# A change to a kernel

A Trainium2 kernel in raw Bass. Each change is traced through the code before it is run; then its result is given, and at the end why.

## The inputs

From the reference program:

~~~python
kernel_name = 'mk_xattn_ffn_d1_seqx_r2_7a6f9c'
~~~

The reference program's inputs, by name, type and shape:

~~~text
x: float32 [8, 1024, 512]
ctx_2048: float32 [8, 1601, 1024]
mask_BxS2_if0: int32 [8, 1601]
L0_xattn_W_in: float32 [512, 512]
L0_xattn_b_in: float32 [512]
L0_xattn_g_res: float32 [512]
L0_xattn_g_init: float32 [1024]
L0_ffn_Wq: float32 [512, 512]
L0_ffn_Wk: float32 [512, 512]
L0_ffn_Wv: float32 [512, 512]
L0_ffn_Wqa: float32 [512, 64]
L0_ffn_Wqb: float32 [64, 512]
L0_ffn_Wka: float32 [512, 64]
L0_ffn_Wkb: float32 [64, 512]
L0_ffn_Wg1a: float32 [512, 16]
L0_ffn_Wg1b: float32 [16, 512]
L0_ffn_bg1: float32 [512]
L0_ffn_Wg2a: float32 [512, 16]
L0_ffn_Wg2b: float32 [16, 512]
L0_ffn_bg2: float32 [512]
L0_ffn_We: float32 [512, 4]
L0_ffn_Wga: float32 [512, 64]
L0_ffn_Wgb: float32 [64, 512]
L0_ffn_norm_w: float32 [64]
L0_ffn_Wo: float32 [512, 512]
~~~

## The kernel

This version passes the check below. Parts that the changes do not touch are left out, as marked.

~~~python
import math
from contextlib import ExitStack
import concourse.bass as bass
from concourse import mybir
ALU = mybir.AluOpType
ACT = mybir.ActivationFunctionType
AX = mybir.AxisListType
F32 = mybir.dt.float32
BF16 = mybir.dt.bfloat16
I32 = mybir.dt.int32
LOOP_FROM, UNROLL = 4, 2
P = 128
D = 512
KC = D // P
H, DK = 8, 64
PAIRS = H // 2
NE = 4
SLOTS = 1 + NE
LORA, GLR = 64, 16
LN_EPS = 1e-5
RMS_EPS = 1e-5
NORMALIZER = 16.0
SCALE = DK ** -0.5
LOGP = -0.001
B_COEF = math.exp(LOGP)
SMALL = 5 + 5 + 5 + 2
LN_A = math.log(-math.expm1(LOGP))
def xattn_ffn(nc, x, ctx_in, lens, w_in, b_in, g_res, g_init, wq, wk, wv, wqa, wqb, wka, wkb,
              wg1a, wg1b, bg1, wg2a, wg2b, bg2, we, wga, wgb, norm_w, wo, out):
    B, S, _ = x.shape
    PLEN, DG = ctx_in.shape[1], ctx_in.shape[2]
    TB = S // P
    NT = B * TB
    LC = -(-PLEN // P)
    LCF = PLEN // P
    TAIL = PLEN - LCF * P
    NCOL = B * LC
# ... lines 38 to 41 left out
    with stack:
        def sb(name, shape, dt=F32):
            return stack.enter_context(nc.sbuf_tensor(name, shape, dt))
        def sem(name):
            return stack.enter_context(nc.semaphore(name))
        bank = [stack.enter_context(nc.psum_tensor(f"bank{i}", [P, D], F32)) for i in range(8)]
# ... lines 48 to 51 left out
        ones_b = sb("ones_b", [P, P], BF16)
        cum_mat = sb("cum_mat", [P, P])
        half_z = sb("half_z", [P, 2])
        sel_e = sb("sel_e", [NE, NE, P], BF16)
        rank = sb("rank", [P, NE])
        minus_half = sb("minus_half", [P, H])
        row_no = sb("row_no", [P, 1])
# ... lines 59 to 115 left out
        l_rank = sb("l_rank", [P, NE])
        l_best = sb("l_best", [P, 1])
        onehot = sb("onehot", [P, NE])
        fac = sb("fac", [P, 1])
        fac_q = sb("fac_q", [P, 1])
        onehot_t = sb("onehot_t", [NE, P], BF16)
        mask2 = sb("mask2", [P, 2, P])
        cum_mat2 = sb("cum_mat2", [P, P])
        z2_half = sb("z2_half", [P, 2, NE])
        mask_row = sb("mask_row", [P, NE, P])
        q1 = sb("q1", [P, D])
        k1 = sb("k1", [P, D])
        q2 = sb("q2", [P, D])
        v = sb("v", [P, 2, D])
        v_e = sb("v_e", [P, NE, D])
# ... lines 131 to 145 left out
        kt1 = sb("kt1", [P, 2, D])
        kt2 = sb("kt2", [P, 2, D])
        q1_t = sb("q1_t", [P, PAIRS, P])
        k1_t = sb("k1_t", [P, PAIRS, P])
        q2_t = sb("q2_t", [P, PAIRS, P])
        k2_t = sb("k2_t", [P, PAIRS, P])
        q2_te = sb("q2_te", [P, NE, PAIRS, P])
        att1 = sb("att1", [P, 2, PAIRS, P])
        att2 = sb("att2", [P, 2, PAIRS, P])
        state = sb("state", [P, PAIRS, SLOTS, DK])
        o = sb("o", [P, D])
        o_sq = sb("o_sq", [P, D])
        o_ss = sb("o_ss", [P, H])
        o_var = sb("o_var", [P, H])
# ... lines 160 to 162 left out
        res = sb("res", [P, 2, D])
        lens_i = lens_rows[0:NCOL, :]
        lens_i32 = lens_i
        lens_f = q2_te[0:NCOL, 0, 1, :]
        lens_t = q2_te[:, 0, 2, 0:NCOL]
        totals = q2_te[:, 0, 3, 0:NCOL].rearrange("p (b c) -> p b c", b=B)
        offs = q2_te[:, 1, 0, 0:NCOL].rearrange("p (b c) -> p b c", b=B)
        ends = q2_te[:, 1, 1, 0:NCOL].rearrange("p (b c) -> p b c", b=B)
        wrapped = q2_te[:, 1, 2, 0:NCOL]
        hi_no = q2_te[:, 1, 3, 0:NCOL]
        w_in_rows = ctx[:, :, :].rearrange("p a n -> p (a n)").rearrange("p (c n) -> p c n", c=KC)
        lo_no = q2_te[:, 2, 0, 0:NCOL]
        thr = q2_te[:, 2, 1, 0:TB + 1]
        col_no = q2_te[:, 2, 2, :]
        row_start = q2_te[:, 2, 3, 0:NT].rearrange("p (b t) -> p b t", b=B)
        before = q2_te[:, 3, 0, 0:NT].rearrange("p (b t) -> p b t", b=B)
        tile_tot = q2_te[:, 3, 1, 0:NT].rearrange("p (b t) -> p b t", b=B)
        row_first = q2_te[:, 3, 2, 0:NT].rearrange("p (b t) -> p b t", b=B)
        reached = v_e[:, 0:2, :].bitcast(BF16).rearrange("p a n -> p (a n)")[:, 0:NCOL * (TB + 1)]\
            .rearrange("p (c j) -> p c j", j=TB + 1)
        hi_hot = v_e[:, 2:4, :].bitcast(BF16).rearrange("p a n -> p (a n)")[:, 0:NCOL * TB]\
# ... lines 184 to 187 left out
        s = {n: sem(n) for n in """
# ... lines 189 to 195 left out
            q1_made k1_made v_made q1_copied k1_copied v_copied
            q2_made k2_made q2_copied k2_maxed k2_subbed k2_exped k2_summed k2_reced k2_faced
            g_normed sig_made silu_made
            hot_turned hot_t_made same_made same_used z2_made masks_made masks_copied
            gt1_made gt2_made dec_made gt1_exped gt2_exped dec_exped dec_kept
            qt1_made qt2_made k2d_made kt1_made kt2_made
            q1_turned k1_turned q2_turned k2_turned q1_t_made k1_t_made q2_t_made k2_t_made q2_te_made
            a1_made a2_made a1e_masked a1o_masked a2e_masked a2o_masked att_summed state_first o_made oe_copied o_copied o_sq_made kv0_made kv1_made kvd_made kv0_added kv1_added
            state_added state_made o_summed o_var_made o_rs_made o_gated_made o_n_made
            o_turned o_t_made y_made res_made
            """.split()}
# ... lines 207 to 214 left out
        def moved(eng, semaphores, tile, par):
            if not isinstance(tile, int) or tile >= 0:
                eng.wait_ge(semaphores[par], (tile - par) * 8 + 16)
        def at(eng, semaphore, tile):
            if isinstance(tile, int):
                if tile < 0:
                    return
                tile = min(tile, NT - 1)
            eng.wait_ge(semaphore, tile + 1)
        def heads(a):
            return a.rearrange("p (h d) -> p h d", h=H)
        def over_heads(col):
            return col.unsqueeze(2).to_broadcast([P, H, DK])
        def run(eng, step):
            for i in range(LOOP_FROM):
                step(i, i % UNROLL)
            with eng.Fori(LOOP_FROM, NT, UNROLL) as i:
                for u in range(UNROLL):
                    step(i + u, u)
            for i in range(NT, NT + 2):
                step(i, i % UNROLL)
        def live(tile):
            return not isinstance(tile, int) or 0 <= tile < NT
        block = stack.enter_context(nc.Block())
        @block.sync
        def _(sp):
            sp.wait_ge(s["consts_made"], 1)
            for b in range(B):
                sp.dma_start(lens_i[b * LCF:(b + 1) * LCF, :],
                             lens[b, 0:LCF * P].rearrange("(c k) -> c k", k=P)).then_inc(s["lens_in"], 16)
            sp.dma_start(lens_i[B * LCF:NCOL, 0:TAIL], lens[:, LCF * P:PLEN]).then_inc(s["lens_in"], 16)
            for dst, src in ((w_in_rows, w_in), (wq_s, wq), (wk_s, wk), (wv_s, wv), (wo_s, wo)):
                sp.dma_start(dst[:, :, :], src.rearrange("(c p) n -> p c n", p=P)).then_inc(s["weights_in"], 16)
            def load_x(t, par):
                at(sp, s["xb_made"], t - 2)
                at(sp, s["xhat_made"], t - 2)
                sp.dma_start(xs[:, par, :], x_rows[bass.ds(t * P, P), :]).then_inc(x_in[par], 16)
            def load_ctx(t, par):
                at(sp, s["dep_made"], t - 2)
                at(sp, s["ctx_sq"], t - 2)
                row = sp.value_load(first_row[0:1, bass.ds(t, 1)], min_val=0, max_val=B * PLEN - P)
                sp.dma_start(ctx[:, par, :], ctx_rows[bass.ds(row, P), :]).then_inc(ctx_loaded[par], 16)
            load_x(0, 0)
            sp.wait_ge(s["tables_ready"], 1)
            sp.wait_ge(s["w_in_turned"], 1)
            def step(i, u):
                if live(i):
                    load_ctx(i, u)
                if isinstance(i, int):
                    if i + 1 < NT:
                        load_x(i + 1, 1 - u)
                else:
                    load_x(i + 1, 1 - u)
                if live(i - 2):
                    at(sp, s["res_made"], i - 2)
                    sp.dma_start(out_rows[bass.ds((i - 2) * P, P), :], res[:, u, :]).then_inc(res_out[u], 16)
            for i in range(LOOP_FROM):
                step(i, i % 2)
            with sp.Fori(LOOP_FROM, NT - 2, 2) as i:
                for u in range(2):
                    step(i + u, u)
            for i in range(NT - 2, NT + 2):
                step(i, i % 2)
            for par in range(2):
                moved(sp, res_out, NT - 2 + par, par)
        @block.gpsimd
        def _(pool):
# ... lines 282 to 285 left out
            g.memset(ident[:, :], 0.0)
            g.memset(cum_mat[:, :], 0.0)
            g.memset(half_z[:, :], -1.0 / NORMALIZER)
            g.memset(sel_e[:, :, :], 0.0)
            g.memset(minus_half[:, :], -0.5)
            g.memset(last_row[:, :], 0.0)
            g.memset(bias_rows[:, :], 0.0)
# ... lines 293 to 308 left out
            def then(ins):
                nonlocal done
                done += 1
                ins.then_inc(s["consts_selected"], 1)
                pool.wait_ge(s["consts_selected"], done)
# ... lines 314 to 322 left out
                            fill=-1.0 / NORMALIZER, base=64, pattern=[[-1, P]], channel_multiplier=1))
            then(g.memset(half_z[64:P, 0:1], 0.0))
            then(g.memset(half_z[0:64, 1:2], 0.0))
            then(g.affine_select(out=sel_e[:, :, :], in_=sel_e[:, :, :], compare_op=ALU.not_equal, fill=1.0, base=0,
                            pattern=[[-1, NE], [0, P]], channel_multiplier=1))
            then(g.affine_select(out=last_row[:, :], in_=last_row[:, :], compare_op=ALU.not_equal, fill=1.0,
                            base=-(P - 1), pattern=[[0, 1]], channel_multiplier=1))
            then(g.affine_select(out=bias_rows[:, :], in_=bias_rows[:, :], compare_op=ALU.not_equal, fill=1.0,
# ... lines 331 to 368 left out
                    g.tensor_tensor(o_rs[:, :], o_var[:, :], minus_half[:, :], ALU.pow).then_inc(s["o_rs_made"], 1)
# ... lines 370 to 399 left out
        def _(act):
# ... lines 401 to 416 left out
            def step(i, u):
# ... lines 418 to 460 left out
                    at(act, s["silu_made"], b - 1)
                    sc.activation(sig[:, :], gate_l[:, 2, :], ACT.Exp, scale=-1.0).then_inc(s["sig_made"], 1)
                if live(c):
                    at(act, s["o_made"], c)
                    at(act, s["o_n_made"], c - 1)
                    oh = heads(o[:, :]).rearrange("p (a two) d -> p a two d", two=2)
                    sc.copy(oh[:, :, 0, :], bank[6][:, 0:PAIRS * DK].rearrange("p (a d) -> p a d", a=PAIRS)).then_inc(s["oe_copied"], 1)
                    sc.copy(oh[:, :, 1, :], bank[7][:, 0:PAIRS * DK].rearrange("p (a d) -> p a d", a=PAIRS)).then_inc(s["o_copied"], 1)
                    at(act, s["oe_copied"], c)
                    at(act, s["o_copied"], c)
                    at(act, s["o_summed"], c - 1)
                    sc.activation(o_sq[:, :], o[:, :], ACT.Square).then_inc(s["o_sq_made"], 1)
                if live(b):
                    at(act, s["gt1_made"], b)
                    at(act, s["q1_turned"], b - 1)
# ... lines 476 to 489 left out
                    for j in range(2):
                        last = sc.activation(dv[:, :, j, 1:SLOTS],
                                      bank[2][:, 8:8 + 2 * PAIRS * NE].rearrange("p (a j s) -> p a j s", a=PAIRS, j=2)[:, :, j, :],
                                      ACT.Exp)
                    last.then_inc(s["dec_exped"], 1)
                if live(a):
                    at(act, s["dep_made"], a)
                    at(act, s["dep_scaled"], a - 2)
                    sc.copy(depool[:, pa, :], bank[5][:, :]).then_inc(s["dep_copied"], 1)
                if live(b):
                    at(act, s["v_made"], b)
# ... lines 501 to 503 left out
                    for e in range(NE):
                        last = sc.mul(v_e[:, e, :], bank[3][:, :], onehot[:, e:e + 1])
                    last.then_inc(s["v_copied"], 1)
                    at(act, s["masks_made"], b)
                    at(act, s["q2_te_made"], b - 1)
                    sc.copy(mask_row[:, :, :], bank[4][:, :].rearrange("p (e t) -> p e t", e=NE)).then_inc(s["masks_copied"], 1)
                if live(c):
                    at(act, s["o_turned"], c)
                    at(act, s["y_made"], c - 1)
                    sc.copy(o_t[:, :, :], bank[6][:, :].rearrange("p (c t) -> p c t", c=KC)).then_inc(s["o_t_made"], 1)
                if live(b):
# ... lines 515 to 517 left out
                    at(act, s["k1_turned"], b)
                    sc.copy(k1_t[:, :, :], bank[4][:, :].rearrange("p (a t) -> p a t", a=PAIRS)).then_inc(s["k1_t_made"], 1)
                    at(act, s["q2_turned"], b)
                    at(act, s["q2_te_made"], b - 1)
                    sc.copy(q2_t[:, :, :], bank[5][:, :].rearrange("p (a t) -> p a t", a=PAIRS)).then_inc(s["q2_t_made"], 1)
                if live(a):
                    at(act, s["xn_turned"], a)
# ... lines 525 to 531 left out
        def _(pe):
            te = nc.tensor
            mm = te.matmul
            pe.wait_ge(s["consts_selected"], 13)
            pe.wait_ge(s["lens_float"], 1)
            te.transpose(bank[0][:, 0:NCOL], lens_f, ident[0:NCOL, 0:NCOL]).then_inc(s["lens_turned"], 1)
            pe.wait_ge(s["lens_turned"], 2)
            mm(bank[1][:, 0:NCOL], triu[:, :], lens_t, start=True, stop=True)
# ... lines 540 to 556 left out
            def rows(j):
                return slice(DK * j, DK * j + DK)
            def turn(bk, src):
                for k in range(KC):
                    last = te.transpose(bank[bk][:, k * P:(k + 1) * P], src[:, k * P:(k + 1) * P], ident[:, :])
                return last
            def product(bk, lhs_t, w):
                for k in range(KC):
                    last = mm(bank[bk][:, :], lhs_t[:, k, :], w[:, k, :], start=(k == 0), stop=(k == KC - 1))
                return last
            def step(i, u):
                a, b, c = i, i - 1, i - 2
                pa, pb, pc = u, 1 - u, u
                def attention(kt, qt, bk, made):
                    for pr in range(PAIRS):
                        for j in range(2):
                            last = mm(bank[bk + j][:, pr * P:(pr + 1) * P], kt[rows(j), pr, :], qt[rows(j), pr, :],
                                      start=True, stop=True)
                    last.then_inc(made, 1)
# ... lines 576 to 602 left out
                if live(b):
# ... lines 604 to 624 left out
                    mm(bank[1][:, :], low[96:96 + GLR + 1, P:2 * P], w_up[96:96 + GLR + 1, 1, :],
                       start=True, stop=True).then_inc(z_made[1], 1)
                if live(c):
                    at(pe, s["a2o_masked"], c)
                    at(pe, s["q1_copied"], c + 1)
                    at(pe, s["q2_te_made"], c)
                    at(pe, s["state_first"], c)
                    for pr in range(PAIRS):
                        for slot in range(SLOTS):
                            for j in range(2):
                                q = q1_t[rows(j), pr, :] if slot == 0 else q2_te[rows(j), slot - 1, pr, :]
                                mm(bank[6 + j][:, pr * DK:(pr + 1) * DK], q, state[rows(j), pr, slot, :],
                                   start=(slot == 0 and pr == 0), stop=False, skip_group_check=True)
                    pe.wait_ge(s["att_summed"], 2 * (c + 1))
                    for j in range(2):
                        for pr in range(PAIRS):
                            hd = slice((2 * pr + j) * DK, (2 * pr + j + 1) * DK)
                            last = mm(bank[6 + j][:, pr * DK:(pr + 1) * DK], att1[:, j, pr, :], v[:, pc, hd],
                                      start=False, stop=True, skip_group_check=True)
                    last.then_inc(s["o_made"], 1)
                    at(pe, s["q2_copied"], c + 1)
                    for bk, prs, made in ((4, (0, 1), s["kv0_made"]), (5, (2, 3), s["kv1_made"])):
                        if bk == 5:
                            at(pe, s["k2_subbed"], c + 1)
                        for n, pr in enumerate(prs):
                            for j in range(2):
                                hd = slice((2 * pr + j) * DK, (2 * pr + j + 1) * DK)
                                last = mm(bank[bk][rows(j), n * NE * DK:(n + 1) * NE * DK], kt2[:, pc, hd],
                                          v_e[:, :, hd], start=True, stop=True)
                        last.then_inc(made, 1)
                    at(pe, s["oe_copied"], c)
                    for pr in range(PAIRS):
                        for j in range(2):
                            hd = slice((2 * pr + j) * DK, (2 * pr + j + 1) * DK)
                            last = mm(bank[6][rows(j), pr * DK:(pr + 1) * DK], kt1[:, pc, hd], v[:, pc, hd],
                                      start=True, stop=True)
                    last.then_inc(s["kvd_made"], 1)
                if live(b):
                    at(pe, l_made[0], b)
                    mm(bank[0][:, :], cum_mat[:, :], gate_l[:, 0, :], start=True, stop=True).then_inc(s["gt1_made"], 1)
                    at(pe, l_made[1], b)
                    mm(bank[1][:, :], cum_mat2[:, :], gate_l[:, 1, :], start=True, stop=True).then_inc(s["gt2_made"], 1)
                    at(pe, l_made[2], b)
                    at(pe, s["g_normed"], b)
                    for pr in range(PAIRS):
                        mm(bank[2][:, 2 * pr:2 * pr + 2], gate_l[:, 0, pr * P:(pr + 1) * P], half_z[:, :],
                           start=True, stop=True)
                        last = mm(bank[2][:, 8 + 8 * pr:16 + 8 * pr], gate_l[:, 1, pr * P:(pr + 1) * P],
                                  z2_half[:, :, :].rearrange("p j e -> p (j e)"), start=True, stop=True)
                    last.then_inc(s["dec_made"], 1)
                if live(a):
                    at(pe, s["dep_w_made"], a)
                    at(pe, s["kv1_added"], a - 2)
                    at(pe, s["dep_copied"], a - 1)
                    mm(bank[5][:, :], w_depool[:, :], ctx[:, pa, 0:D], start=True, stop=False)
                    mm(bank[5][:, :], w_carry[96:P, :], depool[96:P, 1 - pa, :], start=False, stop=True,
                       tile_position=(96, 0)).then_inc(s["dep_made"], 1)
                if live(b):
                    at(pe, s["k1_copied"], b)
                    product(3, xn_t[:, pb], wv_s).then_inc(s["v_made"], 1)
                if live(a):
                    at(pe, s["o_copied"], a - 2)
                    at(pe, s["xhat_t_made"], a)
                    if not live(c):
                        at(pe, s["q1_copied"], a - 1)
                    product(7, xhat_t, w_in_s).then_inc(s["w_made"], 1)
                if live(b):
                    at(pe, s["kv0_added"], b - 1)
                    at(pe, s["q2_copied"], b)
                    for e in range(NE):
                        last = mm(bank[4][:, e * P:(e + 1) * P], sel_e[:, e, :], onehot_t[:, :], start=True, stop=True)
                    last.then_inc(s["masks_made"], 1)
                if live(c):
                    at(pe, s["o_n_made"], c)
                    at(pe, s["state_added"], c)
                    turn(6, o_n).then_inc(s["o_turned"], 1)
                if live(b):
                    at(pe, s["qt1_made"], b)
                    at(pe, s["v_copied"], b)
                    turn(3, e1p).then_inc(s["q1_turned"], 1)
                    at(pe, s["kt1_made"], b)
                    at(pe, s["masks_copied"], b)
                    turn(4, kt1[:, pb]).then_inc(s["k1_turned"], 1)
                if live(c):
                    at(pe, s["o_t_made"], c)
                    at(pe, s["dec_exped"], c + 1)
                    product(2, o_t, wo_s).then_inc(s["y_made"], 1)
                if live(b):
                    at(pe, s["qt2_made"], b)
                    at(pe, s["dep_copied"], b + 1)
                    turn(5, e2p).then_inc(s["q2_turned"], 1)
                if live(a):
                    at(pe, s["xn_made"], a)
                    at(pe, s["gt2_exped"], a - 1)
# ... lines 719 to 725 left out
        def _(dve):
            ve = nc.vector
            n = 0
            def then(ins):
                nonlocal n
                n += 1
                ins.then_inc(s["prologue_step"], 1)
                dve.wait_ge(s["prologue_step"], n)
# ... lines 734 to 739 left out
            def by_batch(ap):
                return ap[:, 0:B * LCF].rearrange("p (b c) -> p b c", b=B), ap[:, B * LCF:NCOL].unsqueeze(2)
# ... lines 742 to 771 left out
            ve.tensor_copy(first_row[:, :], row_first[0:1].rearrange("p b t -> p (b t)")).then_inc(s["tables_ready"], 1)
            then(ve.tensor_scalar(started[:, 0:NT], flat_before, 1.0, None, ALU.min))
            then(ve.tensor_scalar(unstarted[:, 0:NT], started[:, 0:NT], -1.0, 1.0, ALU.mult, ALU.add))
            dve.wait_ge(s["consts_selected"], 13)
            ve.memset(onehot[:, :], 0.0).then_inc(s["tables_ready"], 1)
            dve.wait_ge(s["small_in"], 16 * SMALL)
            ve.tensor_scalar(g_init_s[:, :], g_init_s[:, :], B_COEF, None, ALU.mult)
# ... lines 779 to 782 left out
            def step(i, u):
# ... lines 784 to 829 left out
                if live(b):
                    at(dve, s["l_best_made"], b)
                    at(dve, s["v_copied"], b - 1)
                    at(dve, s["hot_turned"], b - 1)
                    ve.tensor_scalar(onehot[:, :], l_rank[:, :], l_best[:, 0:1], None, ALU.is_equal).then_inc(s["onehot_made"], 1)
                if live(a):
                    at(dve, s["cum_made"], a)
                    at(dve, s["carry_made"], a - 1)
# ... lines 838 to 854 left out
                if live(b):
                    at(dve, s["l_exp_made"], b)
                    at(dve, s["kt2_made"], b - 1)
                    ve.reciprocal(fac[:, :], l_sum[:, :]).then_inc(s["fac_made"], 1)
                    at(dve, s["hot_turned"], b)
                    at(dve, s["masks_made"], b - 1)
                    ve.tensor_copy(onehot_t[:, :], bank[1][0:NE, P:2 * P]).then_inc(s["hot_t_made"], 1)
                    at(dve, s["fac_made"], b)
                    at(dve, s["q2_copied"], b - 1)
                    ve.tensor_scalar(fac_q[:, :], fac[:, :], SCALE, None, ALU.mult).then_inc(s["facq_made"], 1)
                    for j in (0, 2):
                        at(dve, z_made[j], b)
                        at(dve, (s["dec_made"], s["dec_made"], s["sig_made"])[j], b - 1)
                        ve.tensor_scalar(gate_l[:, j, :], bank[j][:, :], -1.0, 40.0, ALU.mult, ALU.min).then_inc(z_min[j], 1)
                if live(c):
                    at(dve, s["q2_t_made"], c)
                    at(dve, s["masks_copied"], c)
                    at(dve, s["o_made"], c - 1)
                    for e in range(NE):
                        last = ve.tensor_tensor(q2_te[:, e, :, :], q2_t[:, :, :],
                                                mask_row[:, e, :].unsqueeze(1).to_broadcast([P, PAIRS, P]), ALU.mult)
                    last.then_inc(s["q2_te_made"], 1)
                if live(b):
                    at(dve, s["same_made"], b)
                    at(dve, s["a2o_masked"], b - 2)
                    at(dve, s["gt2_made"], b - 1)
                    ve.tensor_tensor(mask2[:, pb, :], bank[1][:, 2 * P:3 * P], triu[:, :], ALU.mult)
                    ve.tensor_tensor(cum_mat2[:, :], bank[1][:, 2 * P:3 * P], cum_mat[:, :], ALU.mult).then_inc(s["same_used"], 1)
# ... lines 883 to 894 left out
                if live(b):
# ... lines 896 to 917 left out
                    at(dve, s["kt2_made"], b - 1)
                    ve.tensor_scalar(k2_fac[:, :], k2_rec[:, :], fac[:, 0:1], None, ALU.mult).then_inc(s["k2_faced"], 1)
                if live(c):
                    at(dve, s["o_made"], c)
                    at(dve, s["kv0_made"], c)
                    part = state[:, 0:2, 1:SLOTS, :]
                    ve.tensor_tensor(part, part, bank[4][:, :].rearrange("p (a e d) -> p a e d", a=2, e=NE),
                                     ALU.add).then_inc(s["kv0_added"], 1)
                    at(dve, s["o_sq_made"], c)
                    at(dve, s["o_var_made"], c - 1)
                    ve.tensor_reduce(o_ss[:, :], heads(o_sq[:, :]), AX.X, ALU.add).then_inc(s["o_summed"], 1)
                    at(dve, s["kv1_made"], c)
                    part = state[:, 2:4, 1:SLOTS, :]
                    ve.tensor_tensor(part, part, bank[5][:, :].rearrange("p (a e d) -> p a e d", a=2, e=NE),
                                     ALU.add).then_inc(s["kv1_added"], 1)
                    at(dve, s["o_summed"], c)
                    at(dve, s["o_rs_made"], c - 1)
                    ve.tensor_scalar(o_var[:, :], o_ss[:, :], 1.0 / DK, LN_EPS, ALU.mult, ALU.add).then_inc(s["o_var_made"], 1)
                    at(dve, s["kvd_made"], c)
                    part = state[:, :, 0, :]
                    ve.tensor_tensor(part, part, bank[6][:, 0:PAIRS * DK].rearrange("p (a d) -> p a d", a=PAIRS),
                                     ALU.add).then_inc(s["state_added"], 1)
                if live(b):
                    at(dve, s["gt1_exped"], b)
                    at(dve, s["q1_copied"], b)
# ... lines 943 to 949 left out
                    ve.tensor_scalar(dec_first[:, pb, :, :], dec[:, pb, 0, :, :], keep[:, bass.ds(b, 1)], None,
                                     ALU.mult).then_inc(s["dec_kept"], 1)
                if live(c):
                    at(dve, s["o_gated_made"], c)
                    at(dve, s["o_rs_made"], c)
                    at(dve, s["o_turned"], c - 1)
                    ve.tensor_tensor(heads(o_n[:, :]), heads(o[:, :]), over_heads(o_rs[:, :]),
# ... lines 957 to 987 left out
_INS = ['x', 'ctx_2048', 'mask_BxS2_if0', 'L0_xattn_W_in', 'L0_xattn_b_in', 'L0_xattn_g_res', 'L0_xattn_g_init',
# ... lines 989 to 991 left out
def kernel(**inputs):
# ... lines 993 to 997 left out
    for name in _INS:
        a = np.ascontiguousarray(inputs[name])
        arrays[f"in_{name}"] = a
        args.append(nc.dram_tensor(f"in_{name}", a.shape, mybir.dt.from_np(a.dtype), kind="ExternalInput").ap())
    out = nc.dram_tensor("out", inputs["x"].shape, F32, kind="ExternalOutput").ap()
# ... lines 1003 to 1006 left out
~~~

## The check

Each version is built for the chip and then run in the instruction-level simulator with its race detector on. The run must end, and the outputs must be finite and agree with the reference within bounds. A version can fail by a data race, a semaphore race, a deadlock, NaN or inf, wrong values, a read of memory that it has not written, or a refusal by the build. The simulator fills memory that was never written with NaN and refuses most reads of bytes that still belong to an earlier tile.

## Change 1, to the kernel above

~~~diff
--- before.py
+++ after.py
@@ -23,6 +23,7 @@
 SCALE = DK ** -0.5
 LOGP = -0.001
 B_COEF = math.exp(LOGP)
+SELECTED = 12
 SMALL = 5 + 5 + 5 + 2
 LN_A = math.log(-math.expm1(LOGP))
 def xattn_ffn(nc, x, ctx_in, lens, w_in, b_in, g_res, g_init, wq, wk, wv, wqa, wqb, wka, wkb,
@@ -52,7 +53,6 @@
         ones_b = sb("ones_b", [P, P], BF16)
         cum_mat = sb("cum_mat", [P, P])
         half_z = sb("half_z", [P, 2])
-        sel_e = sb("sel_e", [NE, NE, P], BF16)
         rank = sb("rank", [P, NE])
         minus_half = sb("minus_half", [P, H])
         row_no = sb("row_no", [P, 1])
@@ -116,13 +116,13 @@
         l_rank = sb("l_rank", [P, NE])
         l_best = sb("l_best", [P, 1])
         onehot = sb("onehot", [P, NE])
+        onehot_late = sb("onehot_late", [P, 2, NE])
         fac = sb("fac", [P, 1])
         fac_q = sb("fac_q", [P, 1])
         onehot_t = sb("onehot_t", [NE, P], BF16)
         mask2 = sb("mask2", [P, 2, P])
         cum_mat2 = sb("cum_mat2", [P, P])
         z2_half = sb("z2_half", [P, 2, NE])
-        mask_row = sb("mask_row", [P, NE, P])
         q1 = sb("q1", [P, D])
         k1 = sb("k1", [P, D])
         q2 = sb("q2", [P, D])
@@ -149,7 +149,7 @@
         k1_t = sb("k1_t", [P, PAIRS, P])
         q2_t = sb("q2_t", [P, PAIRS, P])
         k2_t = sb("k2_t", [P, PAIRS, P])
-        q2_te = sb("q2_te", [P, NE, PAIRS, P])
+        scratch = sb("scratch", [P, 4, 4, P])
         att1 = sb("att1", [P, 2, PAIRS, P])
         att2 = sb("att2", [P, 2, PAIRS, P])
         state = sb("state", [P, PAIRS, SLOTS, DK])
@@ -163,21 +163,21 @@
         res = sb("res", [P, 2, D])
         lens_i = lens_rows[0:NCOL, :]
         lens_i32 = lens_i
-        lens_f = q2_te[0:NCOL, 0, 1, :]
-        lens_t = q2_te[:, 0, 2, 0:NCOL]
-        totals = q2_te[:, 0, 3, 0:NCOL].rearrange("p (b c) -> p b c", b=B)
-        offs = q2_te[:, 1, 0, 0:NCOL].rearrange("p (b c) -> p b c", b=B)
-        ends = q2_te[:, 1, 1, 0:NCOL].rearrange("p (b c) -> p b c", b=B)
-        wrapped = q2_te[:, 1, 2, 0:NCOL]
-        hi_no = q2_te[:, 1, 3, 0:NCOL]
+        lens_f = scratch[0:NCOL, 0, 1, :]
+        lens_t = scratch[:, 0, 2, 0:NCOL]
+        totals = scratch[:, 0, 3, 0:NCOL].rearrange("p (b c) -> p b c", b=B)
+        offs = scratch[:, 1, 0, 0:NCOL].rearrange("p (b c) -> p b c", b=B)
+        ends = scratch[:, 1, 1, 0:NCOL].rearrange("p (b c) -> p b c", b=B)
+        wrapped = scratch[:, 1, 2, 0:NCOL]
+        hi_no = scratch[:, 1, 3, 0:NCOL]
         w_in_rows = ctx[:, :, :].rearrange("p a n -> p (a n)").rearrange("p (c n) -> p c n", c=KC)
-        lo_no = q2_te[:, 2, 0, 0:NCOL]
-        thr = q2_te[:, 2, 1, 0:TB + 1]
-        col_no = q2_te[:, 2, 2, :]
-        row_start = q2_te[:, 2, 3, 0:NT].rearrange("p (b t) -> p b t", b=B)
-        before = q2_te[:, 3, 0, 0:NT].rearrange("p (b t) -> p b t", b=B)
-        tile_tot = q2_te[:, 3, 1, 0:NT].rearrange("p (b t) -> p b t", b=B)
-        row_first = q2_te[:, 3, 2, 0:NT].rearrange("p (b t) -> p b t", b=B)
+        lo_no = scratch[:, 2, 0, 0:NCOL]
+        thr = scratch[:, 2, 1, 0:TB + 1]
+        col_no = scratch[:, 2, 2, :]
+        row_start = scratch[:, 2, 3, 0:NT].rearrange("p (b t) -> p b t", b=B)
+        before = scratch[:, 3, 0, 0:NT].rearrange("p (b t) -> p b t", b=B)
+        tile_tot = scratch[:, 3, 1, 0:NT].rearrange("p (b t) -> p b t", b=B)
+        row_first = scratch[:, 3, 2, 0:NT].rearrange("p (b t) -> p b t", b=B)
         reached = v_e[:, 0:2, :].bitcast(BF16).rearrange("p a n -> p (a n)")[:, 0:NCOL * (TB + 1)]\
             .rearrange("p (c j) -> p c j", j=TB + 1)
         hi_hot = v_e[:, 2:4, :].bitcast(BF16).rearrange("p a n -> p (a n)")[:, 0:NCOL * TB]\
@@ -196,11 +196,11 @@
             q1_made k1_made v_made q1_copied k1_copied v_copied
             q2_made k2_made q2_copied k2_maxed k2_subbed k2_exped k2_summed k2_reced k2_faced
             g_normed sig_made silu_made
-            hot_turned hot_t_made same_made same_used z2_made masks_made masks_copied
+            hot_turned hot_t_made same_made same_used z2_made
             gt1_made gt2_made dec_made gt1_exped gt2_exped dec_exped dec_kept
             qt1_made qt2_made k2d_made kt1_made kt2_made
-            q1_turned k1_turned q2_turned k2_turned q1_t_made k1_t_made q2_t_made k2_t_made q2_te_made
-            a1_made a2_made a1e_masked a1o_masked a2e_masked a2o_masked att_summed state_first o_made oe_copied o_copied o_sq_made kv0_made kv1_made kvd_made kv0_added kv1_added
+            q1_turned k1_turned q2_turned k2_turned q1_t_made k1_t_made q2_t_made k2_t_made
+            a1_made a2_made a1e_masked a1o_masked a2e_masked a2o_masked att_summed state_first o_base_made o_base_copied o_half_made o_made o_sum o_sq_made kv0_made kv1_made kvd_made kv0_added kv1_added
             state_added state_made o_summed o_var_made o_rs_made o_gated_made o_n_made
             o_turned o_t_made y_made res_made
             """.split()}
@@ -221,6 +221,8 @@
                     return
                 tile = min(tile, NT - 1)
             eng.wait_ge(semaphore, tile + 1)
+        def summed(eng, tile, part=NE):
+            eng.wait_ge(s["o_sum"], NE * tile + part)
         def heads(a):
             return a.rearrange("p (h d) -> p h d", h=H)
         def over_heads(col):
@@ -257,13 +259,10 @@
             load_x(0, 0)
             sp.wait_ge(s["tables_ready"], 1)
             sp.wait_ge(s["w_in_turned"], 1)
+            load_ctx(0, 0)
             def step(i, u):
-                if live(i):
-                    load_ctx(i, u)
-                if isinstance(i, int):
-                    if i + 1 < NT:
-                        load_x(i + 1, 1 - u)
-                else:
+                if not isinstance(i, int) or i + 1 < NT:
+                    load_ctx(i + 1, 1 - u)
                     load_x(i + 1, 1 - u)
                 if live(i - 2):
                     at(sp, s["res_made"], i - 2)
@@ -286,7 +285,6 @@
             g.memset(ident[:, :], 0.0)
             g.memset(cum_mat[:, :], 0.0)
             g.memset(half_z[:, :], -1.0 / NORMALIZER)
-            g.memset(sel_e[:, :, :], 0.0)
             g.memset(minus_half[:, :], -0.5)
             g.memset(last_row[:, :], 0.0)
             g.memset(bias_rows[:, :], 0.0)
@@ -323,8 +321,6 @@
                             fill=-1.0 / NORMALIZER, base=64, pattern=[[-1, P]], channel_multiplier=1))
             then(g.memset(half_z[64:P, 0:1], 0.0))
             then(g.memset(half_z[0:64, 1:2], 0.0))
-            then(g.affine_select(out=sel_e[:, :, :], in_=sel_e[:, :, :], compare_op=ALU.not_equal, fill=1.0, base=0,
-                            pattern=[[-1, NE], [0, P]], channel_multiplier=1))
             then(g.affine_select(out=last_row[:, :], in_=last_row[:, :], compare_op=ALU.not_equal, fill=1.0,
                             base=-(P - 1), pattern=[[0, 1]], channel_multiplier=1))
             then(g.affine_select(out=bias_rows[:, :], in_=bias_rows[:, :], compare_op=ALU.not_equal, fill=1.0,
@@ -461,15 +457,9 @@
                     at(act, s["silu_made"], b - 1)
                     sc.activation(sig[:, :], gate_l[:, 2, :], ACT.Exp, scale=-1.0).then_inc(s["sig_made"], 1)
                 if live(c):
-                    at(act, s["o_made"], c)
+                    at(act, s["o_base_made"], c)
                     at(act, s["o_n_made"], c - 1)
-                    oh = heads(o[:, :]).rearrange("p (a two) d -> p a two d", two=2)
-                    sc.copy(oh[:, :, 0, :], bank[6][:, 0:PAIRS * DK].rearrange("p (a d) -> p a d", a=PAIRS)).then_inc(s["oe_copied"], 1)
-                    sc.copy(oh[:, :, 1, :], bank[7][:, 0:PAIRS * DK].rearrange("p (a d) -> p a d", a=PAIRS)).then_inc(s["o_copied"], 1)
-                    at(act, s["oe_copied"], c)
-                    at(act, s["o_copied"], c)
-                    at(act, s["o_summed"], c - 1)
-                    sc.activation(o_sq[:, :], o[:, :], ACT.Square).then_inc(s["o_sq_made"], 1)
+                    sc.copy(o[:, :], bank[6][:, :]).then_inc(s["o_base_copied"], 1)
                 if live(b):
                     at(act, s["gt1_made"], b)
                     at(act, s["q1_turned"], b - 1)
@@ -492,6 +482,10 @@
                                       bank[2][:, 8:8 + 2 * PAIRS * NE].rearrange("p (a j s) -> p a j s", a=PAIRS, j=2)[:, :, j, :],
                                       ACT.Exp)
                     last.then_inc(s["dec_exped"], 1)
+                if live(c):
+                    summed(act, c)
+                    at(act, s["o_summed"], c - 1)
+                    sc.activation(o_sq[:, :], o[:, :], ACT.Square).then_inc(s["o_sq_made"], 1)
                 if live(a):
                     at(act, s["dep_made"], a)
                     at(act, s["dep_scaled"], a - 2)
@@ -504,9 +498,6 @@
                     for e in range(NE):
                         last = sc.mul(v_e[:, e, :], bank[3][:, :], onehot[:, e:e + 1])
                     last.then_inc(s["v_copied"], 1)
-                    at(act, s["masks_made"], b)
-                    at(act, s["q2_te_made"], b - 1)
-                    sc.copy(mask_row[:, :, :], bank[4][:, :].rearrange("p (e t) -> p e t", e=NE)).then_inc(s["masks_copied"], 1)
                 if live(c):
                     at(act, s["o_turned"], c)
                     at(act, s["y_made"], c - 1)
@@ -518,7 +509,6 @@
                     at(act, s["k1_turned"], b)
                     sc.copy(k1_t[:, :, :], bank[4][:, :].rearrange("p (a t) -> p a t", a=PAIRS)).then_inc(s["k1_t_made"], 1)
                     at(act, s["q2_turned"], b)
-                    at(act, s["q2_te_made"], b - 1)
                     sc.copy(q2_t[:, :, :], bank[5][:, :].rearrange("p (a t) -> p a t", a=PAIRS)).then_inc(s["q2_t_made"], 1)
                 if live(a):
                     at(act, s["xn_turned"], a)
@@ -532,7 +522,7 @@
         def _(pe):
             te = nc.tensor
             mm = te.matmul
-            pe.wait_ge(s["consts_selected"], 13)
+            pe.wait_ge(s["consts_selected"], SELECTED)
             pe.wait_ge(s["lens_float"], 1)
             te.transpose(bank[0][:, 0:NCOL], lens_f, ident[0:NCOL, 0:NCOL]).then_inc(s["lens_turned"], 1)
             pe.wait_ge(s["lens_turned"], 2)
@@ -626,39 +616,33 @@
                        start=True, stop=True).then_inc(z_made[1], 1)
                 if live(c):
                     at(pe, s["a2o_masked"], c)
-                    at(pe, s["q1_copied"], c + 1)
-                    at(pe, s["q2_te_made"], c)
                     at(pe, s["state_first"], c)
-                    for pr in range(PAIRS):
-                        for slot in range(SLOTS):
-                            for j in range(2):
-                                q = q1_t[rows(j), pr, :] if slot == 0 else q2_te[rows(j), slot - 1, pr, :]
-                                mm(bank[6 + j][:, pr * DK:(pr + 1) * DK], q, state[rows(j), pr, slot, :],
-                                   start=(slot == 0 and pr == 0), stop=False, skip_group_check=True)
-                    pe.wait_ge(s["att_summed"], 2 * (c + 1))
-                    for j in range(2):
+                    def dense(j):
                         for pr in range(PAIRS):
                             hd = slice((2 * pr + j) * DK, (2 * pr + j + 1) * DK)
-                            last = mm(bank[6 + j][:, pr * DK:(pr + 1) * DK], att1[:, j, pr, :], v[:, pc, hd],
-                                      start=False, stop=True, skip_group_check=True)
-                    last.then_inc(s["o_made"], 1)
-                    at(pe, s["q2_copied"], c + 1)
-                    for bk, prs, made in ((4, (0, 1), s["kv0_made"]), (5, (2, 3), s["kv1_made"])):
-                        if bk == 5:
+                            last = mm(bank[6][:, hd], q1_t[rows(j), pr, :], state[rows(j), pr, 0, :],
+                               start=(j == 0 and pr == 0), stop=(j == 1), skip_group_check=True)
+                        return last
+                    dense(0)
+                    for j in range(2):
+                        pe.wait_ge(s["att_summed"], 2 * c + 1 + j)
+                        for pr in range(PAIRS):
+                            hd = slice((2 * pr + j) * DK, (2 * pr + j + 1) * DK)
+                            mm(bank[6][:, hd], att1[:, j, pr, :], v[:, pc, hd],
+                               start=False, stop=(j == 0), skip_group_check=True)
+                    dense(1).then_inc(s["o_base_made"], 1)
+                    at(pe, s["q1_copied"], c + 1)
+                    at(pe, s["k1_copied"], c + 1)
+                    for half, banks in ((0, (7, 3)), (1, (4, 5))):
+                        if half == 1:
+                            at(pe, s["q2_copied"], c + 1)
                             at(pe, s["k2_subbed"], c + 1)
-                        for n, pr in enumerate(prs):
+                        for n in range(2):
                             for j in range(2):
-                                hd = slice((2 * pr + j) * DK, (2 * pr + j + 1) * DK)
-                                last = mm(bank[bk][rows(j), n * NE * DK:(n + 1) * NE * DK], kt2[:, pc, hd],
-                                          v_e[:, :, hd], start=True, stop=True)
-                        last.then_inc(made, 1)
-                    at(pe, s["oe_copied"], c)
-                    for pr in range(PAIRS):
-                        for j in range(2):
-                            hd = slice((2 * pr + j) * DK, (2 * pr + j + 1) * DK)
-                            last = mm(bank[6][rows(j), pr * DK:(pr + 1) * DK], kt1[:, pc, hd], v[:, pc, hd],
-                                      start=True, stop=True)
-                    last.then_inc(s["kvd_made"], 1)
+                                pr = 2 * half + n
+                                last = mm(bank[banks[j]][:, n * NE * DK:(n + 1) * NE * DK], q2_t[rows(j), pr, :],
+                                          state[rows(j), pr, 1:SLOTS, :], start=True, stop=True)
+                        last.then_inc((s["o_half_made"], s["o_made"])[half], 1)
                 if live(b):
                     at(pe, l_made[0], b)
                     mm(bank[0][:, :], cum_mat[:, :], gate_l[:, 0, :], start=True, stop=True).then_inc(s["gt1_made"], 1)
@@ -672,9 +656,10 @@
                         last = mm(bank[2][:, 8 + 8 * pr:16 + 8 * pr], gate_l[:, 1, pr * P:(pr + 1) * P],
                                   z2_half[:, :, :].rearrange("p j e -> p (j e)"), start=True, stop=True)
                     last.then_inc(s["dec_made"], 1)
+                if live(c):
+                    summed(pe, c)
                 if live(a):
                     at(pe, s["dep_w_made"], a)
-                    at(pe, s["kv1_added"], a - 2)
                     at(pe, s["dep_copied"], a - 1)
                     mm(bank[5][:, :], w_depool[:, :], ctx[:, pa, 0:D], start=True, stop=False)
                     mm(bank[5][:, :], w_carry[96:P, :], depool[96:P, 1 - pa, :], start=False, stop=True,
@@ -682,18 +667,27 @@
                 if live(b):
                     at(pe, s["k1_copied"], b)
                     product(3, xn_t[:, pb], wv_s).then_inc(s["v_made"], 1)
-                if live(a):
-                    at(pe, s["o_copied"], a - 2)
+                if live(c):
+                    for bk, prs, made in ((4, (0, 1), s["kv0_made"]), (5, (2, 3), s["kv1_made"])):
+                        if bk == 5:
+                            at(pe, s["dep_copied"], c + 2)
+                        for n, pr in enumerate(prs):
+                            for j in range(2):
+                                hd = slice((2 * pr + j) * DK, (2 * pr + j + 1) * DK)
+                                last = mm(bank[bk][rows(j), n * NE * DK:(n + 1) * NE * DK], kt2[:, pc, hd],
+                                          v_e[:, :, hd], start=True, stop=True)
+                        last.then_inc(made, 1)
+                    for pr in range(PAIRS):
+                        for j in range(2):
+                            hd = slice((2 * pr + j) * DK, (2 * pr + j + 1) * DK)
+                            last = mm(bank[6][rows(j), pr * DK:(pr + 1) * DK], kt1[:, pc, hd], v[:, pc, hd],
+                                      start=True, stop=True)
+                    last.then_inc(s["kvd_made"], 1)
+                if live(a):
                     at(pe, s["xhat_t_made"], a)
                     if not live(c):
                         at(pe, s["q1_copied"], a - 1)
                     product(7, xhat_t, w_in_s).then_inc(s["w_made"], 1)
-                if live(b):
-                    at(pe, s["kv0_added"], b - 1)
-                    at(pe, s["q2_copied"], b)
-                    for e in range(NE):
-                        last = mm(bank[4][:, e * P:(e + 1) * P], sel_e[:, e, :], onehot_t[:, :], start=True, stop=True)
-                    last.then_inc(s["masks_made"], 1)
                 if live(c):
                     at(pe, s["o_n_made"], c)
                     at(pe, s["state_added"], c)
@@ -703,7 +697,7 @@
                     at(pe, s["v_copied"], b)
                     turn(3, e1p).then_inc(s["q1_turned"], 1)
                     at(pe, s["kt1_made"], b)
-                    at(pe, s["masks_copied"], b)
+                    at(pe, s["kv0_added"], b - 1)
                     turn(4, kt1[:, pb]).then_inc(s["k1_turned"], 1)
                 if live(c):
                     at(pe, s["o_t_made"], c)
@@ -712,6 +706,7 @@
                 if live(b):
                     at(pe, s["qt2_made"], b)
                     at(pe, s["dep_copied"], b + 1)
+                    at(pe, s["kv1_added"], b - 1)
                     turn(5, e2p).then_inc(s["q2_turned"], 1)
                 if live(a):
                     at(pe, s["xn_made"], a)
@@ -772,7 +767,7 @@
             ve.tensor_copy(first_row[:, :], row_first[0:1].rearrange("p b t -> p (b t)")).then_inc(s["tables_ready"], 1)
             then(ve.tensor_scalar(started[:, 0:NT], flat_before, 1.0, None, ALU.min))
             then(ve.tensor_scalar(unstarted[:, 0:NT], started[:, 0:NT], -1.0, 1.0, ALU.mult, ALU.add))
-            dve.wait_ge(s["consts_selected"], 13)
+            dve.wait_ge(s["consts_selected"], SELECTED)
             ve.memset(onehot[:, :], 0.0).then_inc(s["tables_ready"], 1)
             dve.wait_ge(s["small_in"], 16 * SMALL)
             ve.tensor_scalar(g_init_s[:, :], g_init_s[:, :], B_COEF, None, ALU.mult)
@@ -831,6 +826,7 @@
                     at(dve, s["l_best_made"], b)
                     at(dve, s["v_copied"], b - 1)
                     at(dve, s["hot_turned"], b - 1)
+                    ve.tensor_scalar(onehot_late[:, pb, :], l_rank[:, :], l_best[:, 0:1], None, ALU.is_equal)
                     ve.tensor_scalar(onehot[:, :], l_rank[:, :], l_best[:, 0:1], None, ALU.is_equal).then_inc(s["onehot_made"], 1)
                 if live(a):
                     at(dve, s["cum_made"], a)
@@ -857,7 +853,7 @@
                     at(dve, s["kt2_made"], b - 1)
                     ve.reciprocal(fac[:, :], l_sum[:, :]).then_inc(s["fac_made"], 1)
                     at(dve, s["hot_turned"], b)
-                    at(dve, s["masks_made"], b - 1)
+                    at(dve, s["same_made"], b - 1)
                     ve.tensor_copy(onehot_t[:, :], bank[1][0:NE, P:2 * P]).then_inc(s["hot_t_made"], 1)
                     at(dve, s["fac_made"], b)
                     at(dve, s["q2_copied"], b - 1)
@@ -866,14 +862,6 @@
                         at(dve, z_made[j], b)
                         at(dve, (s["dec_made"], s["dec_made"], s["sig_made"])[j], b - 1)
                         ve.tensor_scalar(gate_l[:, j, :], bank[j][:, :], -1.0, 40.0, ALU.mult, ALU.min).then_inc(z_min[j], 1)
-                if live(c):
-                    at(dve, s["q2_t_made"], c)
-                    at(dve, s["masks_copied"], c)
-                    at(dve, s["o_made"], c - 1)
-                    for e in range(NE):
-                        last = ve.tensor_tensor(q2_te[:, e, :, :], q2_t[:, :, :],
-                                                mask_row[:, e, :].unsqueeze(1).to_broadcast([P, PAIRS, P]), ALU.mult)
-                    last.then_inc(s["q2_te_made"], 1)
                 if live(b):
                     at(dve, s["same_made"], b)
                     at(dve, s["a2o_masked"], b - 2)
@@ -918,25 +906,21 @@
                     at(dve, s["kt2_made"], b - 1)
                     ve.tensor_scalar(k2_fac[:, :], k2_rec[:, :], fac[:, 0:1], None, ALU.mult).then_inc(s["k2_faced"], 1)
                 if live(c):
-                    at(dve, s["o_made"], c)
-                    at(dve, s["kv0_made"], c)
-                    part = state[:, 0:2, 1:SLOTS, :]
-                    ve.tensor_tensor(part, part, bank[4][:, :].rearrange("p (a e d) -> p a e d", a=2, e=NE),
-                                     ALU.add).then_inc(s["kv0_added"], 1)
-                    at(dve, s["o_sq_made"], c)
-                    at(dve, s["o_var_made"], c - 1)
-                    ve.tensor_reduce(o_ss[:, :], heads(o_sq[:, :]), AX.X, ALU.add).then_inc(s["o_summed"], 1)
-                    at(dve, s["kv1_made"], c)
-                    part = state[:, 2:4, 1:SLOTS, :]
-                    ve.tensor_tensor(part, part, bank[5][:, :].rearrange("p (a e d) -> p a e d", a=2, e=NE),
-                                     ALU.add).then_inc(s["kv1_added"], 1)
-                    at(dve, s["o_summed"], c)
-                    at(dve, s["o_rs_made"], c - 1)
-                    ve.tensor_scalar(o_var[:, :], o_ss[:, :], 1.0 / DK, LN_EPS, ALU.mult, ALU.add).then_inc(s["o_var_made"], 1)
-                    at(dve, s["kvd_made"], c)
-                    part = state[:, :, 0, :]
-                    ve.tensor_tensor(part, part, bank[6][:, 0:PAIRS * DK].rearrange("p (a d) -> p a d", a=PAIRS),
-                                     ALU.add).then_inc(s["state_added"], 1)
+                    at(dve, s["o_half_made"], c)
+                    at(dve, s["o_base_copied"], c)
+                    for e in range(NE):
+                        if e > 0:
+                            summed(dve, c, e)
+                        for n, bk in enumerate((7, 3, 4, 5)):
+                            if e == 0 and n == 2:
+                                at(dve, s["o_made"], c)
+                            def part(whole):
+                                return whole.rearrange("p (a j d) -> p a j d", a=PAIRS, j=2)[
+                                    :, 2 * (n // 2):2 * (n // 2) + 2, n % 2, :]
+                            last = ve.scalar_tensor_tensor(
+                                part(o[:, :]), bank[bk][:, :].rearrange("p (a e d) -> p a e d", a=2, e=NE)[:, :, e, :],
+                                onehot_late[:, pc, e:e + 1], part(o[:, :]), ALU.mult, ALU.add)
+                        last.then_inc(s["o_sum"], 1)
                 if live(b):
                     at(dve, s["gt1_exped"], b)
                     at(dve, s["q1_copied"], b)
@@ -950,6 +934,24 @@
                     ve.tensor_scalar(dec_first[:, pb, :, :], dec[:, pb, 0, :, :], keep[:, bass.ds(b, 1)], None,
                                      ALU.mult).then_inc(s["dec_kept"], 1)
                 if live(c):
+                    at(dve, s["o_sq_made"], c)
+                    at(dve, s["o_var_made"], c - 1)
+                    ve.tensor_reduce(o_ss[:, :], heads(o_sq[:, :]), AX.X, ALU.add).then_inc(s["o_summed"], 1)
+                    at(dve, s["kv0_made"], c)
+                    kept = state[:, 0:2, 1:SLOTS, :]
+                    ve.tensor_tensor(kept, kept, bank[4][:, :].rearrange("p (a e d) -> p a e d", a=2, e=NE),
+                                     ALU.add).then_inc(s["kv0_added"], 1)
+                    at(dve, s["o_summed"], c)
+                    at(dve, s["o_rs_made"], c - 1)
+                    ve.tensor_scalar(o_var[:, :], o_ss[:, :], 1.0 / DK, LN_EPS, ALU.mult, ALU.add).then_inc(s["o_var_made"], 1)
+                    at(dve, s["kv1_made"], c)
+                    kept = state[:, 2:4, 1:SLOTS, :]
+                    ve.tensor_tensor(kept, kept, bank[5][:, :].rearrange("p (a e d) -> p a e d", a=2, e=NE),
+                                     ALU.add).then_inc(s["kv1_added"], 1)
+                    at(dve, s["kvd_made"], c)
+                    kept = state[:, :, 0, :]
+                    ve.tensor_tensor(kept, kept, bank[6][:, 0:PAIRS * DK].rearrange("p (a d) -> p a d", a=PAIRS),
+                                     ALU.add).then_inc(s["state_added"], 1)
                     at(dve, s["o_gated_made"], c)
                     at(dve, s["o_rs_made"], c)
                     at(dve, s["o_turned"], c - 1)
~~~

### Trace

1. Hunks in diff order.
- `SELECTED = 12` replaces the literal 13 for PE and DVE. `sel_e` goes, with its memset and its select.
- `mask_row` goes and `onehot_late` [P,2,NE] arrives. `q2_te` becomes `scratch`, same shape, for the prologue aliases.
- Semaphores: the mask and `q2_te` names go, as do `oe_copied` and `o_copied`. `o_base_made`, `o_base_copied`, `o_half_made`, `o_sum` and the helper `summed` arrive.
- SP: ctx is loaded one tile earlier, with `load_ctx(0, 0)` first.
- ACT: one copy of bank 6 into `o`; Square moves after `dec_exped`; the mask copy and two `q2_te_made` waits go.
- PE: the base goes to bank 6, slot products to banks 7, 3, 4, 5; kv and kvd move after `product(3)`; waits on `kv0_added` and `kv1_added` move.
- DVE: `onehot_late` write, a `same_made` wait, sixteen `scalar_tensor_tensor` per tile, state additions moved later.

2. Constants. One `then(g.affine_select(out=sel_e...` is removed, so the count behind 13 falls by one, to 12. Both printed waiters use `SELECTED`. ACT's prologue is left out. SBUF shrinks: `sel_e` and `mask_row` exceed the 32 bytes of `onehot_late`. The `scratch` aliases keep their indices, and no printed step-loop line uses them.

3. SP. Does the early ctx load overwrite `w_in_rows`, which is ctx? `sp.wait_ge(s["w_in_turned"], 1)` precedes `load_ctx(0, 0)`. Step 0 loads tile 1 into parity 1; step 4 loads tile 5 into parity 1 after `dep_made` and `ctx_sq` of tile 3. At i = NT-2 tile NT-1 is loaded; at NT-1 nothing is. Tile i-1's dependencies need ctx(i-1), already issued, so the earlier wait makes no printed cycle. Each ctx tile is loaded once.

4. Base in bank 6. `dense(0)` has start only at j=0, pr=0, clearing the whole bank's bits. Even heads then accumulate `att1[:, 0]`. Odd heads are first written by `att1[:, 1]` where the bits are clear, then `dense(1)` adds. The Trainium skill's PSUM page gives this idiom: one `first_mm` per bank and quadrant, with later groups on disjoint columns. Row tiles: `dense(0)` uses rows 0-63 and `dense(1)` rows 64-127 in one bank, a possible collision. Between them stand matmuls with K=128 over all rows, so the two row tiles are not adjacent.

5. `att_summed` is awaited at 2c+1, then 2c+2: 1 and 2 for tile 0, 9 and 10 for tile 4. The previous code awaited only 2(c+1). The producer is left out; a separate increment for j=0 then j=1 fits the total.

6. Did bank 6 need the moved `q1_copied` wait? The previous `product(7)` waits for `q1_copied` when c is not live, which ties q1 to bank 7. `k1_copied` precedes `product(3)`, tying k1 to bank 3; `q2_copied` and `k2_subbed` precede banks 4 and 5. In the new code each corresponding wait precedes the slot products. Bank 6 keeps `a2o_masked`.

7. Slot products. For `half=0`, j=0 goes to bank 7 and j=1 to bank 3; for `half=1`, banks 4 and 5. Each pair fills 256 columns, so two fill the 512-column bank. Different row tiles use different banks. `q2_t` is overwritten by ACT only after `q2_turned(b)`, and `turn(5, e2p)` follows these matmuls on PE; the TensorE page says that matmuls complete in program order. The removed `q2_te_made` wait leaves no unprotected reader here.

8. DVE sum. Operands are one PSUM tensor, a [P,1] fp32 scalar and `o` in SBUF; a single PSUM tensor input is legal. `n=0..3` maps banks 7, 3, 4, 5 to half n//2 and odd bit n%2, matching PE. `part` is called at once, so its captured `n` is current, and `n` local to `step` leaves the counter of `then` alone. `o_sum` rises four per tile: tile 0 awaits 1, 2, 3 between passes and ends at 4; tile 4 starts from 16 and ends at 20. Each read of `o` therefore waits for the previous pass, and the first waits for `o_base_copied`. `o_made` is awaited before bank 4.

9. Who writes `onehot_late`? Tile t is written at step t+1 in slot t%2 and read at t+2 in `pc` = t%2. Its write stands directly before the `onehot` write that increments `onehot_made`. PE's onehot transpose then leads to DVE's `hot_turned(b)` wait, long before the read. The slot is next written at step t+3, after the later `o_sum` waits. `same_made(b-1)` guards `onehot_t`; `hot_turned(b)` also follows every earlier PE read.

10. Bank reuse after the sum. `summed(pe, c)` waits for 4c+4 before dep in bank 5, `product(3)`, kv0 in bank 4 and `product(7)`. DVE's sum itself waited for `o_base_copied`, so kvd may replace bank 6 though `oe_copied` is gone. kv1 waits for `dep_copied` of tile a before bank 5. `turn(4)` waits for `kv0_added`, `turn(5)` for `kv1_added`, and `turn(6, o_n)` for `state_added`.

11. Deadlock? PE stops at `summed(c)` after o_half, gt1, gt2 and dec. DVE needs `o_half_made`, `o_made` and `o_base_copied`. ACT makes the copy before its gt1 wait. ACT's Square waits for the sum, then dep is copied, which frees kv1. DVE's additions come after dec work that ACT finishes before Square. The old PE dep also waited for a DVE result at that point, so the new stop adds no printed cycle.

12. `v_e`. Previously kv read `v_e(c)` before `product(3)` signalled `v_made(b)`. Now `v_made(b)` is signalled first, while kv0 and kv1 read `v_e(c)` afterwards. Can ACT's `sc.mul(v_e...)` for b=c+1 overtake them? The printed `at(act, s["v_made"], b)` no longer orders this. kv1's `dep_copied` wait orders ACT before PE, the opposite direction. Three lines between `v_made` and the loop are left out. They must hold the copy into `v` and a wait for the new onehot, and there is room for one wait such as `kv1_made` or `kvd_made`. This author does write such PE waits explicitly: `at(act, s["y_made"], c - 1)` beside `o_turned(c)`. The point cannot be settled from the printed lines.

13. State. Slot products read `state` before kv on PE; `kv0_added` waits for `kv0_made(c)`, later on the same queue, so the addition cannot precede those reads. The next tile's `dense` waits for `state_first`. `v` is double-buffered, so ACT's v(b) write does not touch v(c) during kvd.

14. Weighing. The algebra is preserved: selecting the slot after the product gives the masked-query sum, and finite states times zero stay finite. The riskiest access is the later kv read of `v_e` against ACT's rewrite. If no wait stands in the omitted lines, it is a data race on many schedules. Printed habits favour a wait there, and the other moved waits close. The forecast is a pass, with a data race as the main alternative.

Verdict before the run: it passes the check (chance of passing: 66 in 100).

### Result

The version failed with a data race.

~~~text
PsumBankConflict: PSUM bank conflict (core 0): PE WRITE(bank6) and the earlier PE WRITE(bank6) both use PSUM bank 6, partitions 0-31, and nothing orders them: the earlier instruction is PE instruction #263 and engine PE is only synchronized with PE instructions through #256. PSUM collision: two Tensor Engine matmuls from different row tiles (stationary operands at SBUF partitions 0 and 64, tiling mode 64x128) write the same PSUM bank quadrant (partitions 0-127 and 0-127) without ordering. The PE array runs different row tiles of one tiling mode concurrently; on trn2 this is NRT error 1004 (PSUM_COLLISION) at 4 or more fp32 columns per matmul and silently wrong sums at 1-2 columns.
Prior Instruction I-1512 :  PE Matmult out=[dt.float32@bank6_set+384:[[512, 128], [1, 64]]] in=[dt.float32@state_set+960:[[1280, 64], [1, 64]], dt.float32@q1_t_set+384:[[512, 64], [1, 128]]] start_tensor_calc=False stop_tensor_calc=False tile_size=(64, 128) tile_position=(0, 0) 
Current Instruction I-1523 :  PE Matmult out=[dt.float32@bank6_set+64:[[512, 128], [1, 64]]] in=[dt.float32@state_set+81920:[[1280, 64], [1, 64]], dt.float32@q1_t_set+32768:[[512, 64], [1, 128]]] start_tensor_calc=False stop_tensor_calc=True tile_size=(64, 128) tile_position=(64, 0) 
~~~

## Trying a fix

The message names two PE writes of bank 6. Prior I-1512 is `dense(0)` at `pr` 3: column 6 * 64 = 384, rows 0-63. Current I-1523 is `dense(1)` at `pr` 0: column 64, operands at partition 64 (64 * 1280 = 81920 in `state`). Two `att_summed` waits and eight `att1` matmuls separate them, but those waits order PE behind the mask work, not behind #263. Step 4 saw the two row tiles and wrongly accepted the intervening matmuls as ordering. The change set it off by moving odd heads from bank 7 into bank 6. `dense(1)` needs a wait on the completion of the last `dense(0)` matmul; placed directly before it, the wait leaves the `att1` matmuls free. The printed slot products keep one row tile per bank.

~~~diff
--- before.py
+++ after.py
@@ -203,5 +203,5 @@
             a1_made a2_made a1e_masked a1o_masked a2e_masked a2o_masked att_summed state_first o_base_made o_base_copied o_half_made o_made o_sum o_sq_made kv0_made kv1_made kvd_made kv0_added kv1_added
             state_added state_made o_summed o_var_made o_rs_made o_gated_made o_n_made
-            o_turned o_t_made y_made res_made
+            o_turned o_t_made y_made res_made o_even_made
             """.split()}
         z_made = [sem(f"z_made{j}") for j in range(3)]
@@ -624,5 +624,5 @@
                                start=(j == 0 and pr == 0), stop=(j == 1), skip_group_check=True)
                         return last
-                    dense(0)
+                    dense(0).then_inc(s["o_even_made"], 1)
                     for j in range(2):
                         pe.wait_ge(s["att_summed"], 2 * c + 1 + j)
@@ -631,4 +631,5 @@
                             mm(bank[6][:, hd], att1[:, j, pr, :], v[:, pc, hd],
                                start=False, stop=(j == 0), skip_group_check=True)
+                    at(pe, s["o_even_made"], c)
                     dense(1).then_inc(s["o_base_made"], 1)
                     at(pe, s["q1_copied"], c + 1)
~~~

`o_even_made` rises once per live tile, so `at` waits for c + 1, reached by a matmul already issued; no cycle arises. Semaphores return to their earlier number: five removed, four added by the change, one here. The wait orders all `dense(0)` writes, since matmuls complete in order. The main risk is a hidden second fault: ACT's rewrite of `v_e` may race the moved kv reads unless a left-out line holds a wait. Chance of passing: 66 in 100.

The patched version passed the check.

The run confirms that one counted wait between `dense(0)` and `dense(1)` clears the check; the patched version was not run on a chip. The patch cures the fault: it gives up only the freedom of `dense(1)` to start while `dense(0)` is unfinished, and takes back no part of the change. "those waits order PE behind the mask work" is a guess, since the lines that increment `att_summed` are left out.

## Why change 1 failed

Software must order different row tiles of one tiling mode that write one PSUM bank and quadrant: the failure message and the Trainium skill's PSUM page both say so, and queue order on PE is not enough. Before the change `bank[6 + j]` protected these lines, as each row tile had its own bank.

On a chip an actual overlap gives error 1004 or wrong sums. Whether the K=128 matmuls between would in practice keep the two apart was not tested.

The trace in hindsight. Step 4 went wrong. It saw "a possible collision" and closed it with "the two row tiles are not adjacent", assuming unchecked that intervening full-height matmuls order the row tiles. Step 7 applied the separate-bank test to the slot products, but it was not carried back to step 4. Step 6 guesses at reasons for the waits, but its pairing of waits with banks stands.

Step 12's worry about `v_e` rests on lines that the patched version leaves unchanged; that version passed, so the checker found no such race. Its claim that kv1's `dep_copied` wait orders ACT before PE, and not the reverse, is right.

To carry over. When matmuls from different row tiles of one tiling mode are moved into one PSUM bank and quadrant, look for a wait, direct or through another engine, on the completion of the first tile's last matmul, or an explicit drain, before the second tile's; full-height matmuls issued between them are neither.
